# A change to a kernel

A Trainium2 kernel in raw Bass. Each change is traced through the code before it is run; then its result is given, and at the end why.

## The inputs

From the reference program:

~~~python
kernel_name = 'mk_adaln_d1_jaxref_r8_fc0b66'
~~~

The reference program's inputs, by name, type and shape:

~~~text
L0_attn_x: float32 [8, 1024, 128]
L0_attn_ln1_w: float32 [128]
L0_attn_ln1_b: float32 [128]
L0_attn_q_w: float32 [64, 128]
L0_attn_q_b: float32 [64]
L0_attn_k_w: float32 [64, 128]
L0_attn_k_b: float32 [64]
L0_attn_v_w: float32 [128, 128]
L0_attn_v_b: float32 [128]
L0_attn_o_w: float32 [128, 128]
L0_attn_o_b: float32 [128]
L0_attn_ln2_w: float32 [128]
L0_attn_ln2_b: float32 [128]
L0_attn_f1_w: float32 [512, 128]
L0_attn_f1_b: float32 [512]
L0_attn_f2_w: float32 [128, 512]
L0_attn_f2_b: float32 [128]
L0_ffn_gate_w: float32 [16, 128]
L0_ffn_gate_bias: float32 [16]
L0_ffn_w1: float32 [16, 64, 128]
L0_ffn_w2: float32 [16, 128, 64]
L0_ffn_w3: float32 [16, 64, 128]
L0_ffn_ws1: float32 [64, 128]
L0_ffn_ws2: float32 [128, 64]
L0_ffn_ws3: float32 [64, 128]
L0_c: float32 [8, 128]
L0_wmod: float32 [128, 768]
~~~

## The kernel

This version passes the check below. Parts that the changes do not touch are left out, as marked.

~~~python
from contextlib import ExitStack
import concourse.bass as bass
from concourse import mybir
F32 = mybir.dt.float32
F32R = mybir.dt.float32r
BF16 = mybir.dt.bfloat16
ALU = mybir.AluOpType
ACT = mybir.ActivationFunctionType
AX = mybir.AxisListType
P = 128
D = 128
F = 64
NSEQ = 8
STEPS = 8
TILES = 4
W = TILES * P
E = 16
NG = 4
UNITS = 8
ALLU = UNITS + 1
FC = 4
LN_EPS = 1e-5
ATTN_EPS = 1e-6
MASKED = -1e30
SENTINEL = -2e30
CHOSEN = 2e30
MLP_SLOT = 6
GA, SB, CB, GB = range(4)
ROW_SA, ROW_CA, ROW_GA = range(3)
def layer_kernel(nc, a):
    x_v = a["x"].rearrange("(q s t p) d -> q s p t d", q=2, s=STEPS, t=TILES)
    out_v = a["out"].rearrange("(q s t p) d -> q s p t d", q=2, s=STEPS, t=TILES)
    with ExitStack() as ctx:
        def sb(name, shape, dt=F32):
            return ctx.enter_context(nc.sbuf_tensor(name, shape, dt))
        def ps(name, shape):
            return ctx.enter_context(nc.psum_tensor(name, shape, F32))
        def sem(name):
            return ctx.enter_context(nc.semaphore(name))
# ... lines 40 to 46 left out
        f1b = sb("f1b", [P, FC])
        cT = sb("cT", [P, NSEQ])
        silu_c = sb("silu_c", [P, NSEQ])
        ob_row = sb("ob_row", [P, D])
        gb_row = sb("gb_row", [P, E])
# ... lines 52 to 54 left out
        gate_w = sb("gate_w", [P, E])
        modr = sb("modr", [P, 3, NSEQ, D])
        modc = sb("modc", [P, 4, NSEQ])
        gaf2b = sb("gaf2b", [P, NSEQ])
        bq = sb("bq", [P, 2])
        vb_row = sb("vb_row", [P, D])
# ... lines 61 to 91 left out
        x1 = sb("x1", [P, 2, TILES, D])
        un = sb("un", [P, 2, TILES, D])
        u2T_h = sb("u2T_h", [P, 2, W], F32R)
        u2T_l = sb("u2T_l", [P, 2, W], F32R)
# ... lines 96 to 100 left out
        X = sb("X", [P, 2, TILES, D])
# ... lines 102 to 136 left out
        psP = ps("psP", [P, 2, W])
        banks = [psA[:, :], psB[:, :], psC[:, :], psY[:, :], psR[:, 0, :], psR[:, 1, :], psP[:, 0, :], psP[:, 1, :]]
        GLO_POOL = (3, 5)
        def wait_glo(eng, s, i):
            mine = [k for k in range(2 * FC) if (k in GLO_POOL) == (i in GLO_POOL)]
            eng.wait_ge(g_lo_pool if i in GLO_POOL else g_lo_dve, len(mine) * s + mine.index(i) + 1)
        def yT_of(q):
            return psY[:, :] if q else psP[:, 1, :]
        scores, nums, kv = psP[:, :, 0:P], psR[:, :, 0:D + 1], psR[:, 0, D + 4:2 * D + 5]
        small_in, attn_in, moe_in = sem("small_in"), sem("attn_in"), sem("moe_in")
        s_silu, s_cb, s_modr_ps, s_modr_cp, s_modc_ps, s_setup = (
            sem(n) for n in ("c_silu", "c_spread", "modr_ps", "modr_copied", "modc_ps", "setup_step"))
        s_fold_ps, s_wvo, s_vb_ps, s_modr, s_weights, s_pool0 = (
            sem(n) for n in ("fold_ps", "wvo_ready", "vbias_ps", "modr_ready", "weights_ready", "pool_consts"))
        xa_in = [sem("xa_in0"), sem("xa_in1")]
# ... lines 152 to 165 left out
        S = {n: sem(n) for n in names}
# ... lines 167 to 172 left out
        ROUTE = 13
        def iterations(eng, iteration):
            iteration(None, 0, 1, 2)
            with eng.Fori(1, STEPS - 2) as t:
                iteration(t - 1, t, t + 1, t + 2)
            iteration(STEPS - 3, STEPS - 2, STEPS - 1, None)
            iteration(STEPS - 2, STEPS - 1, None, None)
            iteration(STEPS - 1, None, None, None)
        wait_value = {e.engine: e.alloc_register("wait_value") for e in (nc.sync, nc.tensor, nc.vector)}
        def stand_alone(eng, semaphore, value):
            if not isinstance(value, int):
                eng.reg_mov(wait_value[eng.engine], value)
                value = wait_value[eng.engine]
            eng.wait_ge(small_in, 16 * len(SMALL))
            eng.wait_ge(semaphore, value)
        row_order = sorted(range(NSEQ), key=lambda b: b % (NSEQ // 2))
        def seq(s, q):
            return s // 2 + NSEQ // 2 * q
        def wide(row, n=TILES):
            return row.unsqueeze(1).to_broadcast([P, n, row.shape[-1]])
        raw_w1, raw_w3, raw_w2 = X, Xo, h2T
        raw_f1, raw_f2 = g, gu
# ... lines 195 to 202 left out
        cspread = x1
        flat = lambda t3: t3[:, :, :, :].rearrange("p a b c -> p (a b c)")
        SMALL = [(cT[:, :], "cT"), (flat(wmod)[:, 0:6 * D], "wmod"), (vecs[:, :], "vecs"), (f1b[:, :], "f1b")]
        ATTN = [(raw_vw, "v_w"), (raw_owT, "o_wT"), (raw_qk[:, :], "qk_wT"), (ident[:, :], "ident"),
                (causal[:, :], "causal"), (carry[:, :], "carry"), (raw_f1[:, 0, :], "f1_wT"),
                (ob_row[:, :], "o_b_row"), (gb_row[:, :], "gate_b_row")]
        MOE = [(flat(raw_w1), "w1T"), (flat(raw_w3), "w3T"), (raw_w2[:, :, :].rearrange("p a b -> p (a b)"), "w2T"),
# ... lines 210 to 214 left out
        def _(sp):
            def rows_of(view, q, s):
                return view[q, bass.ds(s, 1), :, :, :].rearrange("o p t d -> (o p) t d")
            def load_x(dst, loaded, s):
                for q in range(2):
                    sp.dma_start(dst[:, q, :, :], rows_of(x_v, q, s)).then_inc(loaded[q], 16)
            def get(places, done):
                for dst, name in places:
                    sp.dma_start(dst, a[name]).then_inc(done, 16)
            get(SMALL, small_in)
            load_x(xa, xa_in, 0)
            get(ATTN, attn_in)
            get(MOE, moe_in)
            sp.wait_ge(u_ready, 2)
# ... lines 229 to 249 left out
        def _(pe):
            def product(out, w_h, w_l, x_h, x_l, start=True, stop=True):
                pe.matmul(out, w_h, x_h, start=start, stop=False)
                pe.matmul(out, w_l, x_h, start=False, stop=False)
                return pe.matmul(out, w_h, x_l, start=False, stop=stop)
            pe.wait_ge(small_in, 16 * len(SMALL))
            pe.wait_ge(s_cb, 1)
            wm = flat(wmod)
            for b in row_order:
                pe.matmul(banks[b][:, 0:3 * D], cspread[:, b // TILES, b % TILES, :], wm[:, 0:3 * D],
                          start=True, stop=True).then_inc(s_modr_ps, 1)
            pe.wait_ge(s_modr_cp, NSEQ)
            for j in range(4):
                last = pe.matmul(psA[:, j * NSEQ:(j + 1) * NSEQ], wm[:, (2 + j) * D:(3 + j) * D], silu_c[:, :],
                                 start=True, stop=True)
            last.then_inc(s_modc_ps, 1)
            pe.wait_ge(attn_in, 16 * len(ATTN))
            pe.matmul(psB[:, 0:D], raw_vw, raw_owT, start=True, stop=True)
            for k in range(2):
# ... lines 269 to 278 left out
            def transposes(bank, src, done):
                for t in range(TILES):
                    last = pe.transpose(bank[:, t * P:(t + 1) * P], src[:, t, :], ident[:, :])
                last.then_inc(done, 1)
            def p_transpose(p, q):
                pe.wait_ge(u1_ready, 2 * p + q + 1)
                if q == 0 and not (isinstance(p, int) and p == 0):
                    pe.wait_ge(sc_ready, TILES * p)
                transposes(psP[:, q, :], u1[:, q, :, :], u1T_ps)
            def p_v(p, q):
                pe.wait_ge(u1hi, 2 * p + q + 1)
                pe.wait_ge(u1lo, 2 * p + q + 1)
                for t in range(TILES):
                    cols = slice(t * P, (t + 1) * P)
                    last = product(psP[:, q, cols], u1T_h[:, q, cols], u1T_l[:, q, cols], wv_h[:, :], wv_l[:, :])
                last.then_inc(v_ps, 1)
            def p_qk(p, k):
                pe.wait_ge(v_ready, 2 * p + k + 1)
                for q in range(2):
                    last = product(psP[:, k, :], wqk_h[:, 2 * k + q, :], wqk_l[:, 2 * k + q, :],
                                   u1T_h[:, q, :], u1T_l[:, q, :], start=(q == 0), stop=(q == 1))
                last.then_inc(k_ps if k else q_ps, 1)
            def p_kt(p):
                pe.wait_ge(q_relu, p + 1)
                pe.wait_ge(kT_ready, p + 1)
                for t in range(TILES):
                    last = pe.transpose(psP[:, 0, t * P:(t + 1) * P], kT[:, t * P:(t + 1) * P], ident[:, :])
                last.then_inc(kt_ps, 1)
            def a_scores(c, s, t):
                if t == 0:
                    pe.wait_ge(qT_ready, s + 1)
                    pe.wait_ge(kT_ready, s + 1)
                    pe.wait_ge(kt_ready, s + 1)
                    pe.wait_ge(k_relu, s + 1)
                    if c is not None:
                        pe.wait_ge(out_ready, 2 * c + 1)
                else:
                    pe.wait_ge(sc_ready, TILES * s + t)
                cols = slice(t * P, (t + 1) * P)
                for q in range(2):
                    rows = slice(F * q, F * q + F)
                    last = pe.matmul(scores[:, q, :], kT[rows, cols], qT[rows, cols], start=True, stop=True)
                last.then_inc(sc_ps, 1)
            def a_sums(s, t):
                if t == 0:
                    pe.wait_ge(v_ready, 2 * s + 2)
                    pe.wait_ge(state_ready, s + 1)
                    if not (isinstance(s, int) and s == 0):
                        pe.wait_ge(tanh_done, s)
                        pe.wait_ge(combT_ready, s)
                else:
                    pe.wait_ge(x1_ready, TILES * s + t)
                for q in range(2):
                    rows = slice(F * q, F * q + F)
                    pe.matmul(kv[rows, :], kt[:, t, rows], v1[:, q, t, :], start=True, stop=True)
                pe.wait_ge(sc_ready, TILES * s + t + 1)
                if t:
                    pe.wait_ge(state_sum, TILES * s + t)
                cols = slice(t * P, (t + 1) * P)
                for q in range(2):
                    rows = slice(F * q, F * q + F)
                    pe.matmul(nums[:, q, :], scT[:, t % 2, q, :], v1[:, q, t, :], start=True, stop=False)
                    last = pe.matmul(nums[:, q, :], qT[rows, cols], state[rows, :], start=False, stop=True)
                last.then_inc(num_ps, 1)
            def a_transpose2(s, q):
                pe.wait_ge(u2b_ready if q else u2_ready, s + 1)
                transposes(psR[:, q, :], un[:, q, :, :], u2T_ps)
            def a_f1(c, s, i):
                q, j = i // FC, i % FC
# ... lines 348 to 358 left out
            def a_f2(s, i):
                q, j = i // FC, i % FC
                pe.wait_ge(g_hi, 2 * FC * s + i + 1)
                wait_glo(pe, s, i)
                product(psR[:, q, :], f2_h[:, j, :], f2_l[:, j, :], ghi[:, i % 3, :], glo[:, i % 3, :],
                        start=(j == 0), stop=(j == FC - 1)).then_inc(f2_ps, 1)
            def a_y2T(s, q):
                pe.wait_ge(y2_ready, 2 * s + q + 1)
                for t in range(TILES):
                    last = pe.transpose(psR[:, q, t * P:(t + 1) * P], y2[:, q, t * P:(t + 1) * P], ident[:, :])
                last.then_inc(y2T_ps, 1)
            def a_transpose3(s, q):
                pe.wait_ge(u3b_ready if q else u3_ready, s + 1)
                transposes(psR[:, q, :], un[:, q, :, :], u3T_ps)
            def a_gate(s):
                pe.wait_ge(h2_ready, 2 * s + 2)
                for k in range(8):
                    last = pe.matmul(psR[:, 0, k * E:(k + 1) * E], h2T[:, k // TILES, (k % TILES) * P:(k % TILES + 1) * P],
                                     gate_w[:, :], start=True, stop=True)
                last.then_inc(gate_ps, 1)
            def a_parts(s):
                stand_alone(pe, parts_ready, s + 1)
                wb = psR[:, 1, :].bitcast(BF16)
                for k in range(8):
                    last = pe.transpose(wb[0:3 * E, k * P:(k + 1) * P], parts[:, k, :], ident_b[:, :])
                last.then_inc(parts_ps, 1)
# ... lines 385 to 406 left out
            def c_comb(c, n):
                q, uu = n // ALLU, n % ALLU
                if uu == UNITS:
                    return
                if n == 0:
                    pe.wait_ge(combT_ready, c + 1)
                if n:
                    pe.wait_ge(hid_ready, 2 * ALLU * c + n)
                pe.matmul(psC[:, :], sel[:, uu, :], combT[:, q * W:(q + 1) * W], start=True, stop=True).then_inc(comb_ps, 1)
            def c_down(c, n, s):
                q, uu = n // ALLU, n % ALLU
                pe.wait_ge(hid_hi, 2 * ALLU * c + n + 1)
                pe.wait_ge(hid_lo, 2 * ALLU * c + n + 1)
                if n == ALLU:
                    pe.wait_ge(y_ready, 2 * c + 1)
                if n == 0 and s is None:
                    pe.wait_ge(out_ready, 2 * c)
                rows = slice(0, P) if uu < UNITS else slice(F, P)
                product(psY[:, :], w2_h[rows, uu, :], w2_l[rows, uu, :], hid_h[rows, n % 3, :], hid_l[rows, n % 3, :],
                        start=(uu == 0), stop=(uu == UNITS)).then_inc(w2_ps, 1)
            def c_yT(c, q):
                pe.wait_ge(y_ready, 2 * c + q + 1)
                if q == 0:
                    pe.wait_ge(k_relu, min(c + 3, STEPS) if isinstance(c, int) else c + 3)
                for t in range(TILES):
                    last = pe.transpose(yT_of(q)[:, t * P:(t + 1) * P], y[:, t * P:(t + 1) * P], ident[:, :])
                last.then_inc(yT_ps, 1)
            pe.wait_ge(s_weights, 1)
            for q in range(2):
                p_transpose(0, q)
            for q in range(2):
                p_v(0, q)
            for k in range(2):
                p_qk(0, k)
            p_kt(0)
            a_scores(None, 0, 0)
            a_scores(None, 0, 1)
            a_sums(0, 0)
            def iteration(c, s, p, m):
                for n in range(2 * ALLU + 2):
                    mlp = n == MLP_SLOT and s is not None
                    shared = n % ALLU == UNITS
                    if mlp:
                        if c is None:
                            pe.wait_ge(s_weights, 2)
                            pe.wait_ge(moe_in, 16 * len(MOE))
                        for i in range(2 * FC + 2):
                            if i < 2 * FC:
                                a_f1(c, s, i)
                            if c is not None and i == 1:
                                c_down(c, n - 2, s)
                            if c is not None and i == 2 * FC:
                                c_up(c, n, s)
                                c_comb(c, n)
                            if i >= 2:
                                a_f2(s, i - 2)
                    if s is not None and n == 18:
                        c_up(s, 0, None)
                    if p is not None and n == (17 if c is not None else 9):
                        p_kt(p)
                    if c is not None and shared:
                        c_down(c, n - 2, s)
                    if c is not None and 1 <= n < 2 * ALLU and not mlp:
                        c_up(c, n, s)
                    if s is not None and 1 <= n < TILES - 1:
                        a_scores(None, s, n + 1)
                    if p is not None and n == 3:
                        p_transpose(p, 0)
                        p_transpose(p, 1)
                    if s is not None and n == 7:
                        a_y2T(s, 0)
                        a_y2T(s, 1)
                    if c is not None and 1 <= n < 2 * ALLU and not mlp:
                        c_comb(c, n)
                    if s is not None and n == 11:
                        a_transpose3(s, 0)
                        a_transpose3(s, 1)
                    if s is not None and n == 12:
                        a_gate(s)
                    if p is not None and n == 5:
                        p_qk(p, 0)
                    if s is not None and n == 5:
                        a_transpose2(s, 0)
                        a_transpose2(s, 1)
                    if p is not None and n == 5:
                        p_qk(p, 1)
                    if p is not None and n == (2 * ALLU + 1 if c is not None else 13):
                        a_scores(None, p, 1)
                    if c is not None and n >= 2 and not shared and not mlp:
                        c_down(c, n - 2, s)
                    if s is not None and 1 <= n < TILES:
                        a_sums(s, n)
                    if p is not None and n == 4:
                        p_v(p, 0)
                        p_v(p, 1)
                    if c is not None and n == 12:
                        c_yT(c, 0)
                    if p is not None and n == (18 if c is not None else 11):
                        a_scores(c, p, 0)
                    if s is not None and n == 18:
                        a_parts(s)
                if s is not None:
                    c_comb(s, 0)
                if p is not None:
                    a_sums(p, 0)
                if c is not None:
                    c_yT(c, 1)
            iterations(pe, iteration)
        @block.scalar
        def _(act):
            act.wait_ge(small_in, 16 * len(SMALL))
            act.activation(silu_c[:, :], cT[:, :], ACT.Silu).then_inc(s_silu, 1)
            def normalise(dst, src, name, q):
                for t in range(TILES):
                    k = q * TILES + t
                    last = act.activation(dst[:, q, t, :], src[:, q, t, :], ACT.Identity, scale=rstd[name][:, k:k + 1],
                                          bias=shift[name][:, k:k + 1])
                return last
            def m_norm(m, q):
                act.wait_ge(shift_done["x"], m + 1)
                normalise(u, xa, "x", q).then_inc(u_ready, 1)
            def p_norm(p, q):
                act.wait_ge(shift_done["h"], p + 1)
                if not (isinstance(p, int) and p == 0):
                    act.wait_ge(kT_ready, p)
                normalise(u1, h, "h", q).then_inc(u1_ready, 1)
            def p_u1hi(p, q):
                act.wait_ge(u1T_ps, 2 * p + q + 1)
                act.activation(u1T_h[:, q, :], psP[:, q, :], ACT.Copy).then_inc(u1hi, 1)
            def p_exp(p, k):
                act.wait_ge(k_ps if k else q_ps, p + 1)
                act.activation((eQ, eK)[k].rearrange("p t d -> p (t d)"), psP[:, k, :], ACT.Exp, bias=bq[:, k:k + 1])
            def p_relu(p, k):
                if k == 0 and not (isinstance(p, int) and p == 0):
                    act.wait_ge(num_ps, TILES * p)
                act.activation((qT, kT)[k][:, :], psP[:, k, :], ACT.Relu, bias=bq[:, k:k + 1]).then_inc(k_relu if k else q_relu, 1)
            def p_kt(p):
                act.wait_ge(kt_ps, p + 1)
                act.activation(kt[:, :, :].rearrange("p t d -> p (t d)"), psP[:, 0, :], ACT.Copy).then_inc(kt_ready, 1)
            def a_norm2(s):
                act.wait_ge(shift_done["x1"], s + 1)
                normalise(un, x1, "x1", 1).then_inc(u2b_ready, 1)
            def a_norm3(s):
                act.wait_ge(shift_done["X"], s + 1)
                normalise(un, X, "X", 1).then_inc(u3b_ready, 1)
            def a_u2hi(s):
                act.wait_ge(u2T_ps, 2 * s + 1)
                act.activation(u2T_h[:, 0, :], psR[:, 0, :], ACT.Copy).then_inc(u2hi, 1)
            def a_gelu(s, i):
                act.wait_ge(f1_ps, 2 * FC * s + i + 1)
                if i >= 2:
                    act.wait_ge(g_hi, 2 * FC * s + i - 1)
                    wait_glo(act, s, i - 2)
                act.activation(gf[:, i % 2, :], (psA, psB)[i % 2][:, :], ACT.Gelu,
                               bias=f1bias[:, i % FC:i % FC + 1]).then_inc(gelu_done, 1)
            def a_y2(s, q):
                act.wait_ge(f2_ps, 2 * FC * s + FC * q + FC)
                b = seq(s, q)
                act.activation(y2[:, q, :], psR[:, q, :], ACT.Identity, scale=modc[:, GA, bass.ds(b, 1)],
                               bias=gaf2b[:, bass.ds(b, 1)]).then_inc(y2_ready, 1)
            def a_h2(s, q):
                act.wait_ge(u3T_ps, 2 * s + q + 1)
                b = seq(s, q)
                act.activation(h2T[:, q, :], psR[:, q, :], ACT.Identity, scale=modc[:, CB, bass.ds(b, 1)],
                               bias=modc[:, SB, bass.ds(b, 1)]).then_inc(h2_ready, 1)
            def a_tanh(s):
                act.wait_ge(gate_ps, s + 1)
                act.activation(th[:, :, :].rearrange("p k e -> p (k e)"), psR[:, 0, 0:8 * E], ACT.Tanh,
                               scale=0.5).then_inc(tanh_done, 1)
            def a_combT(s):
                act.wait_ge(parts_ps, s + 1)
                act.activation(combT[:, :], psR[0:3 * E, 1, :].bitcast(BF16), ACT.Copy).then_inc(combT_ready, 1)
            def c_silu(c, n):
                uu = n % ALLU
                act.wait_ge(w1_ps, 2 * ALLU * c + n + 1)
                if uu < UNITS:
                    act.activation(g[:, n % 2, :], psA[:, :], ACT.Silu).then_inc(silu_done, 1)
                else:
                    act.activation(g[F:P, n % 2, :], psC[0:F, :], ACT.Silu).then_inc(silu_done, 1)
            def c_hi(c, n):
                act.wait_ge(hid_ready, 2 * ALLU * c + n + 1)
                rows = slice(0, P) if n % ALLU < UNITS else slice(F, P)
                act.activation(hid_h[rows, n % 3, :], hid[rows, n % 3, :], ACT.Copy).then_inc(hid_hi, 1)
            def c_y(c, q):
                act.wait_ge(w2_ps, 2 * ALLU * c + ALLU * q + ALLU)
                act.activation(y[:, :], psY[:, :], ACT.Copy,
                               scale=modc[:, GB, bass.ds(seq(c, q), 1)]).then_inc(y_ready, 1)
# ... lines 594 to 652 left out
                        m_norm(m, 1)
                    if s is not None and n == 10:
                        a_norm3(s)
                    if s is not None and n == 11:
                        a_h2(s, 0)
                        a_h2(s, 1)
                    if s is not None and n == 12:
                        a_tanh(s)
                    if p is not None and n == (17 if c is not None else 10):
                        p_kt(p)
                    if s is not None and n == 18:
                        c_silu(s, 0)
                        a_combT(s)
                if c is not None:
                    c_y(c, 1)
            iterations(act, iteration)
        @block.gpsimd
        def _(pool):
            pool.memset(expo[:, :], -0.5).then_inc(s_pool0, 1)
            pool.memset(minus[:, :], -1.0).then_inc(s_pool0, 1)
            pool.memset(eps[:, :], LN_EPS).then_inc(s_pool0, 1)
            pool.wait_ge(s_pool0, 3)
            def inv_std(name, s):
                pool.wait_ge(mv_done[name], s + 1)
                pool.tensor_tensor(ve[name][:, :], mv[name][:, :, 1], eps[:, :], ALU.add).then_inc(ve_done[name], 1)
                pool.tensor_tensor(negm[name][:, :], mv[name][:, :, 0], minus[:, :], ALU.mult).then_inc(negm_done[name], 1)
                pool.wait_ge(ve_done[name], s + 1)
                pool.tensor_tensor(rstd[name][:, :], ve[name][:, :], expo[:, :], ALU.pow).then_inc(rstd_done[name], 1)
                pool.wait_ge(negm_done[name], s + 1)
                pool.wait_ge(rstd_done[name], s + 1)
                pool.tensor_tensor(shift[name][:, :], negm[name][:, :], rstd[name][:, :], ALU.mult).then_inc(shift_done[name], 1)
            def modrow(r, s, q):
                row = modr[:, r, bass.ds(seq(s, q), 1), :]
                return row.to_broadcast([P, TILES, D])
            def m_scale(m, q):
                pool.wait_ge(u_ready, 2 * m + q + 1)
                pool.tensor_tensor(u[:, q, :, :], u[:, q, :, :], modrow(ROW_CA, m, q), ALU.mult).then_inc(u_scaled, 1)
            def m_shift(m, q, halves=None):
                pool.wait_ge(u_scaled, halves or 2 * m + q + 1)
                pool.tensor_tensor(h[:, q, :, :], u[:, q, :, :], modrow(ROW_SA, m, q), ALU.add).then_inc(h_ready, 1)
            def p_hb(s, p, q):
                if s is not None:
                    pool.wait_ge(x1_ready, TILES * s + TILES)
                pool.tensor_tensor(hb[:, q, :, :], h[:, q, :, :], wide(ob_row[:, :]), ALU.add).then_inc(hb_ready, 1)
            def a_gate_x1(s, q):
                pool.wait_ge(x1_ready, TILES * s + TILES)
                pool.tensor_tensor(xg[:, q, :, :], x1[:, q, :, :], modrow(ROW_GA, s, q), ALU.mult).then_inc(x1_gated, 1)
            def a_mix(s, q):
                pool.wait_ge(x1_gated, 2 * s + q + 1)
                pool.wait_ge(xb_in[q], 16 * s + 16)
                pool.tensor_tensor(xg[:, q, :, :], xg[:, q, :, :], xb[:, q, :, :], ALU.add).then_inc(xg_ready, 1)
            def a_glo(s, i):
                pool.wait_ge(g_hi, 2 * FC * s + i + 1)
                pool.tensor_tensor(glo[:, i % 3, :], gf[:, i % 2, :], ghi[:, i % 3, :].bitcast(F32),
                                   ALU.subtract).then_inc(g_lo_pool, 1)
            def a_h2lo(s, q):
                pool.wait_ge(h2hi, 2 * s + q + 1)
                pool.tensor_tensor(h2_l[:, q, :], h2T[:, q, :], h2_h[:, q, :].bitcast(F32), ALU.subtract).then_inc(h2lo, 1)
            def c_lo(c, n):
                pool.wait_ge(hid_hi, 2 * ALLU * c + n + 1)
                pool.tensor_tensor(hid_l[:, n % 3, :], hid[:, n % 3, :], hid_h[:, n % 3, :].bitcast(F32),
                                   ALU.subtract).then_inc(hid_lo, 1)
            inv_std("x", 0)
            pool.wait_ge(s_modr, 1)
            m_scale(0, 0)
            m_shift(0, 0, halves=2)
            inv_std("h", 0)
            for q in range(2):
                p_hb(None, 0, q)
            inv_std("x", 1)
            pool.wait_ge(u1_ready, 2)
            for q in range(2):
                m_scale(1, q)
                m_shift(1, q)
            inv_std("h", 1)
            def iteration(c, s, p, m):
                for n in range(2 * ALLU + 2):
                    if c is not None and 1 <= n <= 2 * ALLU:
                        c_lo(c, n - 1)
                    if s is not None and n == 4:
                        inv_std("x1", s)
                    if s is not None and n == 5:
                        if c is None:
                            pool.wait_ge(s_modr, NSEQ // 2 + 1)
                        a_gate_x1(s, 0)
                    if s is not None and n == MLP_SLOT:
                        a_mix(s, 0)
                        a_glo(s, 3)
                        a_gate_x1(s, 1)
                        a_glo(s, 5)
                        a_mix(s, 1)
                    if p is not None and n == MLP_SLOT:
                        p_hb(s, p, 0)
                        p_hb(s, p, 1)
                    if m is not None and n == 7:
                        inv_std("x", m)
                    if s is not None and n == 9:
                        inv_std("X", s)
                    if m is not None and n == 10:
                        m_scale(m, 0)
                    if m is not None and n == 11:
                        m_shift(m, 0)
                    if m is not None and n == 12:
                        m_scale(m, 1)
                    if m is not None and n == 13:
                        m_shift(m, 1)
                    if s is not None and n == 16:
                        a_h2lo(s, 0)
                    if c is not None and n == 1:
                        a_h2lo(c, 1)
                if m is not None:
                    inv_std("h", m)
            iterations(pool, iteration)
        @block.vector
        def _(dve):
            link = [0]
            def chain(ins):
                link[0] += 1
                ins.then_inc(s_setup, 1)
                dve.wait_ge(s_setup, link[0])
            def bn(name, src, k):
                return dve.bn_stats(stats[name][:, k, :], src)
            def aggregate(name, s):
                stand_alone(dve, st_done[name], s + 1)
                for k in range(8):
                    last = dve.bn_aggr(mv[name][:, k, :], stats[name][:, k, :])
                last.then_inc(mv_done[name], 1)
            def normalise(dst, src, name, q):
                for t in range(TILES):
                    k = q * TILES + t
                    last = dve.tensor_scalar(dst[:, q, t, :], src[:, q, t, :], mv[name][:, k, 0:1],
                                             rstd[name][:, k:k + 1], ALU.subtract, ALU.mult)
                return last
            def m_stats(m, k):
                if k % TILES == 0:
                    dve.wait_ge(xa_in[k // TILES], 16 * m + 16)
                last = bn("x", xa[:, k // TILES, k % TILES, :], k)
                if k == 7:
                    last.then_inc(st_done["x"], 1)
            def p_stats(p, q, halves=None):
                dve.wait_ge(h_ready, halves or 2 * p + q + 1)
                for t in range(TILES):
                    last = bn("h", h[:, q, t, :], q * TILES + t)
                if q:
                    last.then_inc(st_done["h"], 1)
                    aggregate("h", p)
            def p_u1lo(p, q):
                dve.wait_ge(u1hi, 2 * p + q + 1)
                dve.tensor_tensor(u1T_l[:, q, :], psP[:, q, :], u1T_h[:, q, :].bitcast(F32), ALU.subtract).then_inc(u1lo, 1)
            def p_v(p, q):
                dve.wait_ge(v_ps, 2 * p + q + 1)
                dve.tensor_tensor(v1[:, q, :, 0:D], psP[:, q, :].rearrange("p (t d) -> p t d", t=TILES),
                                  wide(vb_row[:, :]), ALU.add).then_inc(v_ready, 1)
            def p_elu(p, k):
                dve.wait_ge(k_relu if k else q_relu, p + 1)
                dve.scalar_tensor_tensor(out=(qT, kT)[k][:, :], in0=(eQ, eK)[k].rearrange("p t d -> p (t d)"), scalar=1.0,
                                         in1=(qT, kT)[k][:, :], op0=ALU.min, op1=ALU.add).then_inc(kT_ready if k else qT_ready, 1)
            def a_mask(s, t):
                dve.wait_ge(sc_ps, TILES * s + t + 1)
                if t >= 2:
                    dve.wait_ge(num_ps, TILES * s + t - 1)
                dve.tensor_tensor(scT[:, t % 2, :, :], scores, wide(causal[:, :], 2), ALU.mult).then_inc(sc_ready, 1)
            def a_x1(s, t):
# ... lines 816 to 820 left out
                if t:
                    dve.wait_ge(state_sum, n - 1)
                dve.tensor_tensor(state[:, :], state[:, :], kv, ALU.add).then_inc(state_sum, 1)
                dve.tensor_scalar(den[:, t % 2, :], nums[:, :, D], ATTN_EPS, None, ALU.add).then_inc(den_ready, 1)
                dve.wait_ge(den_ready, n)
                dve.reciprocal(rden[:, t % 2, :], den[:, t % 2, :]).then_inc(rden_ready, 1)
                dve.wait_ge(rden_ready, n)
                for q in range(2):
                    last = dve.scalar_tensor_tensor(out=x1[:, q, t, :], in0=nums[:, q, 0:D], scalar=rden[:, t % 2, q:q + 1],
                                                    in1=hb[:, q, t, :], op0=ALU.mult, op1=ALU.add)
                last.then_inc(x1_ready, 1)
                if t == TILES - 1:
                    dve.wait_ge(state_sum, n)
                    dve.tensor_scalar(state[:, :], state[:, :], carry[:, bass.ds(s, 1)], None, ALU.mult).then_inc(state_ready, 1)
            def a_x1stats(s, t):
                dve.wait_ge(x1_ready, TILES * s + t + 1)
                for q in range(2):
                    last = bn("x1", x1[:, q, t, :], q * TILES + t)
                if t == TILES - 1:
                    last.then_inc(st_done["x1"], 1)
            def a_norm2(s):
                dve.wait_ge(rstd_done["x1"], s + 1)
                normalise(un, x1, "x1", 0).then_inc(u2_ready, 1)
            def a_u2hi(s):
                dve.wait_ge(u2T_ps, 2 * s + 2)
                dve.tensor_copy(u2T_h[:, 1, :], psR[:, 1, :]).then_inc(u2hi_dve, 1)
            def a_u2lo(s, q):
                dve.wait_ge(u2hi_dve if q else u2hi, s + 1)
                dve.tensor_tensor(u2T_l[:, q, :], psR[:, q, :], u2T_h[:, q, :].bitcast(F32), ALU.subtract).then_inc(u2lo, 1)
            def a_ghi(s, i):
                dve.wait_ge(gelu_done, 2 * FC * s + i + 1)
                dve.tensor_copy(ghi[:, i % 3, :], gf[:, i % 2, :]).then_inc(g_hi, 1)
                if i not in GLO_POOL:
                    dve.wait_ge(g_hi, 2 * FC * s + i + 1)
                    dve.tensor_tensor(glo[:, i % 3, :], gf[:, i % 2, :], ghi[:, i % 3, :].bitcast(F32),
                                      ALU.subtract).then_inc(g_lo_dve, 1)
            def a_X(s, q):
                dve.wait_ge(y2T_ps, 2 * s + q + 1)
                dve.wait_ge(xg_ready, 2 * s + q + 1)
                if q == 0 and not (isinstance(s, int) and s == 0):
                    dve.wait_ge(Xo_ready, 16 * s)
                dve.tensor_tensor(X[:, q, :, :], psR[:, q, :].rearrange("p (t d) -> p t d", t=TILES), xg[:, q, :, :],
                                  ALU.add).then_inc(X_ready, 1)
            def a_stats3(s, q):
                dve.wait_ge(X_ready, 2 * s + q + 1)
                for t in range(TILES):
                    last = bn("X", X[:, q, t, :], q * TILES + t)
                if q:
                    last.then_inc(st_done["X"], 1)
            def a_norm3(s):
                dve.wait_ge(rstd_done["X"], s + 1)
                normalise(un, X, "X", 0).then_inc(u3_ready, 1)
            def a_h2hi(s, q):
                dve.wait_ge(h2_ready, 2 * s + q + 1)
                dve.tensor_copy(h2_h[:, q, :], h2T[:, q, :]).then_inc(h2hi, 1)
            def a_route(s, link):
# ... lines 877 to 886 left out
                if link == 0:
                    dve.tensor_scalar(score[:, :, :], th[:, :, :], 0.5, 0.5, ALU.mult, ALU.add)
                    last = dve.scalar_tensor_tensor(out=biased[:, :, :], in0=th[:, :, :], scalar=0.5, in1=wide(gb_row[:, :], 8),
                                                    op0=ALU.mult, op1=ALU.add)
                elif link == 1:
                    last = dve.tensor_reduce(gmax[:, :], biased[:, :, :].rearrange("p k (g e) -> p (k g) e", g=NG), AX.X, ALU.max)
# ... lines 893 to 899 left out
                elif link == 5:
                    last = dve.tensor_reduce(rank[:, :], gt[:, :, :, :].rearrange("p k g e -> p (k g) e"), AX.X, ALU.add)
                elif link == 6:
                    last = dve.tensor_scalar(penalty[:, :, :].rearrange("p k g -> p (k g)"), rank[:, :], 1.5, MASKED,
                                             ALU.is_ge, ALU.mult)
                elif link == 7:
                    pen = penalty[:, :, :].unsqueeze(3).to_broadcast([P, 8, NG, E // NG])
                    last = dve.tensor_tensor(cand[:, :, 0:E].rearrange("p k (g e) -> p k g e", g=NG),
                                             biased[:, :, :].rearrange("p k (g e) -> p k g e", g=NG), pen, ALU.add)
                elif link == 8:
                    for k in range(8):
                        last = dve.max(top[:, k, :], cand[:, k, 0:E])
                elif link == 9:
                    last = dve.memset(top[:, :, 4:8], SENTINEL)
                elif link == 10:
                    for k in range(8):
                        last = dve.match_replace(marked[:, k, :], top[:, k, :], cand[:, k, :], CHOSEN)
                elif link == 11:
                    for dst in (comb[:, :, :], parts[:, :, 0:E]):
                        last = dve.scalar_tensor_tensor(out=dst, in0=marked[:, :, 0:E], scalar=CHOSEN / 2,
                                                        in1=score[:, :, :], op0=ALU.is_ge, op1=ALU.mult)
                elif link == 12:
                    for dst in (rest[:, :, :], parts[:, :, E:2 * E]):
                        last = dve.tensor_tensor(dst, comb[:, :, :], parts[:, :, 0:E], ALU.subtract)
                else:
                    last = dve.tensor_tensor(parts[:, :, 2 * E:3 * E], rest[:, :, :], parts[:, :, E:2 * E], ALU.subtract)
                    last.then_inc(parts_ready, 1)
                    return
                last.then_inc(route, 1)
            def c_gu(c, n):
                q, uu = n // ALLU, n % ALLU
                dve.wait_ge(silu_done, 2 * ALLU * c + n + 1)
                if uu == UNITS:
                    dve.tensor_tensor(hid[F:P, n % 3, :], psC[F:P, :], g[F:P, n % 2, :], ALU.mult).then_inc(hid_ready, 1)
                    return
                i = 2 * UNITS * c + UNITS * q + uu + 1
                dve.wait_ge(w3_ps, i)
                dve.tensor_tensor(gu[:, n % 2, :], psB[:, :], g[:, n % 2, :], ALU.mult).then_inc(gu_ready, 1)
            def c_hidden(c, n):
                q, uu = n // ALLU, n % ALLU
                if uu == UNITS:
                    return
                i = 2 * UNITS * c + UNITS * q + uu + 1
                dve.wait_ge(gu_ready, i)
                dve.wait_ge(comb_ps, i)
                dve.tensor_tensor(hid[:, n % 3, :], psC[:, :], gu[:, n % 2, :], ALU.mult).then_inc(hid_ready, 1)
            def c_out(c, q):
                dve.wait_ge(yT_ps, 2 * c + q + 1)
                dve.wait_ge(Xo_ready, 16 * c + 16)
                if isinstance(c, int) and c > 0:
                    dve.wait_ge(stored[q], 16 * c)
                dve.tensor_tensor(o[:, q, :, :], yT_of(q).rearrange("p (t d) -> p t d", t=TILES), Xo[:, q, :, :],
                                  ALU.add).then_inc(out_ready, 1)
            def split(hi, lo, src):
                chain(dve.tensor_copy(hi, src))
                return dve.tensor_tensor(lo, src, hi.bitcast(F32), ALU.subtract)
            def sign_of(v, sign):
                chain(dve.tensor_scalar(sign, v, 0.0, 2.0, ALU.is_ge, ALU.mult))
                chain(dve.tensor_scalar(sign, sign, 1.0, None, ALU.subtract))
            def clamp(v, sign):
                chain(dve.tensor_tensor(v, v, sign, ALU.mult))
                return dve.scalar_tensor_tensor(out=v, in0=v, scalar=0.25, in1=sign, op0=ALU.max, op1=ALU.mult)
            dve.memset(v1[:, :, :, D:D + 1], 1.0)
            dve.memset(cand[:, :, E:E + 4], SENTINEL)
            dve.memset(state[:, :], 0.0).then_inc(state_ready, 1)
            dve.wait_ge(s_silu, 1)
            dve.tensor_copy(flat(cspread).rearrange("p (b m) -> p b m", b=NSEQ),
                            silu_c[:, :].unsqueeze(2).to_broadcast([P, NSEQ, P])).then_inc(s_cb, 1)
            for k in range(8):
                m_stats(0, k)
            aggregate("x", 0)
            for i, b in enumerate(row_order):
                dve.wait_ge(s_modr_ps, i + 1)
                dve.tensor_copy(modr[:, :, b, :], banks[b][:, 0:3 * D].rearrange("p (r d) -> p r d", r=3)).then_inc(s_modr_cp, 1)
                if i % 2:
                    dve.wait_ge(s_modr_cp, i + 1)
                    for k in (b - NSEQ // 2, b):
                        last = dve.tensor_scalar(modr[:, ROW_CA, k, :], modr[:, ROW_CA, k, :], 1.0, None, ALU.add)
                    last.then_inc(s_modr, 1)
            row = lambda r: modr[:, r, :, :].rearrange("p b d -> p (b d)")
            modrow = lambda r: modr[:, r, NSEQ // 2:NSEQ // 2 + 1, :].to_broadcast([P, TILES, D])
            dve.wait_ge(s_modr, 1)
            dve.wait_ge(u_ready, 2)
            dve.tensor_tensor(u[:, 1, :, :], u[:, 1, :, :], modrow(ROW_CA), ALU.mult).then_inc(u_scaled, 1)
            dve.wait_ge(u_scaled, 2)
            dve.tensor_tensor(h[:, 1, :, :], u[:, 1, :, :], modrow(ROW_SA), ALU.add).then_inc(h_ready, 1)
            dve.wait_ge(small_in, 16 * len(SMALL))
            dve.wait_ge(s_fold_ps, 1)
            chain(dve.tensor_copy(wvo, psB[:, 0:D]))
            dve.tensor_copy(ln1b_sp, vecs[:, LN1B:LN1B + 1].to_broadcast([P, P]))
            dve.tensor_copy(vb_sp, vecs[:, VB:VB + 1].to_broadcast([P, P])).then_inc(s_wvo, 1)
            for q in range(2):
                p_stats(0, q, halves=2)
            dve.wait_ge(s_modc_ps, 1)
            dve.tensor_tensor(bq[:, :], psC[:, 0:2], vecs[:, QB:QB + 2], ALU.add)
            dve.tensor_tensor(f1bias[:, :], psY[:, 0:FC], f1b[:, :], ALU.add)
            chain(dve.tensor_copy(modc[:, :, :], psA[:, 0:4 * NSEQ].rearrange("p (j b) -> p j b", j=4)))
            dve.wait_ge(attn_in, 16 * len(ATTN))
            dve.tensor_scalar(gb_row[:, :], gb_row[:, :], 0.5, None, ALU.add)
            qk = raw_qk[:, :]
            chain(dve.tensor_scalar(qk, qk, vecs[:, LN1W:LN1W + 1], None, ALU.mult))
            split(wqk_h[:, :, :].rearrange("p a b -> p (a b)"), wqk_l[:, :, :].rearrange("p a b -> p (a b)"), qk)
            dve.wait_ge(s_vb_ps, 1)
            chain(dve.tensor_copy(vb_row[:, :], psR[:, 0, 0:D]))
            chain(dve.tensor_scalar(wvo, wvo, vecs[:, LN1W:LN1W + 1], None, ALU.mult))
            split(wv_h[:, :], wv_l[:, :], wvo).then_inc(s_weights, 1)
            for k in range(8):
                m_stats(1, k)
            aggregate("x", 1)
            def split_moe(hi, lo, src):
                return split(hi[:, 0:UNITS, :].rearrange("p a b -> p (a b)"), lo[:, 0:UNITS, :].rearrange("p a b -> p (a b)"), src)
            p_u1lo(0, 0)
            p_u1lo(0, 1)
            chain(dve.tensor_scalar(raw_f1[:, 0, :], raw_f1[:, 0, :], vecs[:, LN2W:LN2W + 1], None, ALU.mult))
            split(f1_h[:, :, :].rearrange("p a b -> p (a b)"), f1_l[:, :, :].rearrange("p a b -> p (a b)"), raw_f1[:, 0, :])
            chain(dve.tensor_scalar(modc[:, CB, :], modc[:, CB, :], 1.0, None, ALU.add))
            for gate in (GA, GB):
                sign_of(modc[:, gate, :], rank[:, 0:NSEQ])
                chain(clamp(modc[:, gate, :], rank[:, 0:NSEQ]))
            chain(dve.tensor_scalar(gaf2b[:, :], modc[:, GA, :], vecs[:, F2B:F2B + 1], None, ALU.mult))
            p_v(0, 0)
            dve.wait_ge(moe_in, 16 * len(MOE))
            split_moe(w1_h, w1_l, flat(raw_w1))
            p_v(0, 1)
            split_moe(w3_h, w3_l, flat(raw_w3))
            p_elu(0, 0)
            sign_of(row(ROW_GA), flat(un))
            p_elu(0, 1)
            split(f2_h[:, :, :].rearrange("p a b -> p (a b)"), f2_l[:, :, :].rearrange("p a b -> p (a b)"), raw_f2[:, 0, :])
            split(w1_h[:, UNITS, :], w1_l[:, UNITS, :], raw_sh[:, 0, 0:P])
            split(w2_h[F:P, UNITS, :], w2_l[F:P, UNITS, :], raw_sh[F:P, 1, 0:P])
            a_mask(0, 0)
            a_mask(0, 1)
            clamp(row(ROW_GA), flat(un)).then_inc(s_modr, 1)
            def rest_of_setup(n):
                if n == 0:
                    for q in range(2):
                        p_stats(1, q)
                elif n == 1:
                    split_moe(w2_h, w2_l, raw_w2[:, :, :].rearrange("p a b -> p (a b)")).then_inc(s_weights, 1)
            route_slots = {13: (0, 3), 14: (3, 6), 15: (6, 9), 16: (9, 11), 17: (11, 14)}
            def iteration(c, s, p, m):
                for n in range(2 * ALLU + 2):
                    if n == MLP_SLOT and s is not None:
                        for i in range(2 * FC):
                            a_ghi(s, i)
                            if m is not None:
                                m_stats(m, i)
                    links = list(range(*route_slots.get(n, (0, 0)))) if s is not None else []
                    if n == 2 * ALLU - 1:
                        while len(links) > 1:
                            a_route(s, links.pop(0))
                    if c is not None and 1 <= n < 2 * ALLU:
                        c_gu(c, n)
                    if s is not None and n == 8:
                        a_stats3(s, 1)
                    if s is not None and n == 9:
                        aggregate("X", s)
                    if s is not None and 1 <= n < TILES - 1:
                        a_mask(s, n + 1)
                    if links:
                        a_route(s, links.pop(0))
                    if c is not None and 1 <= n < 2 * ALLU:
                        c_hidden(c, n)
                    for link in links:
                        a_route(s, link)
                    if m is not None and n == MLP_SLOT:
                        aggregate("x", m)
                    if p is not None and n == 3:
                        p_u1lo(p, 0)
                        p_u1lo(p, 1)
                    if s is not None and n < TILES:
                        a_x1(s, n)
                        a_x1stats(s, n)
                        if n == TILES - 1:
                            aggregate("x1", s)
                        if c is None:
                            rest_of_setup(n)
                    if p is not None and n == 4:
                        p_v(p, 0)
                        p_v(p, 1)
                    if s is not None and n == 4:
                        a_norm2(s)
                    if s is not None and n == 5:
                        a_u2lo(s, 0)
                        a_u2hi(s)
                        a_u2lo(s, 1)
                    if s is not None and n == 7:
                        a_X(s, 0)
                        a_X(s, 1)
                        a_stats3(s, 0)
                    if p is not None and n == (11 if c is not None else 9):
                        p_elu(p, 0)
                        p_elu(p, 1)
                    if s is not None and n == 10:
                        a_norm3(s)
                    if c is not None and n == 1:
                        a_h2hi(c, 1)
                    if s is not None and n == 12:
                        a_h2hi(s, 0)
                    if c is not None and n == 12:
                        c_out(c, 0)
                    if m is not None and n == 17:
                        p_stats(m, 0)
                    if p is not None and n == (18 if c is not None else 12):
                        a_mask(p, 0)
                    if s is not None and n == 18:
                        c_gu(s, 0)
                    if m is not None and n == 18:
                        p_stats(m, 1)
                if p is not None:
                    a_mask(p, 1)
# ... lines 1112 to 1116 left out
def kernel(**inputs):
# ... lines 1118 to 1121 left out
    def get(name):
        return np.asarray(inputs["L0_" + name])
    qT, kT = get("attn_q_w").T, get("attn_k_w").T
    none = np.zeros_like(qT)
    two = lambda v: np.concatenate([v, v])
    vecs = [get("attn_ln1_w"), get("attn_ln1_b"), get("attn_ln2_w"), get("attn_ln2_b"), two(get("attn_q_b")),
            two(get("attn_k_b")), get("attn_v_b"), get("attn_f2_b")]
    chunks = lambda wT: wT.reshape(-1, P, wT.shape[1]).transpose(1, 0, 2).reshape(P, -1)
    w2 = get("ffn_w2").transpose(0, 2, 1).reshape(E * F, D)
    index = np.arange(P)
    group = np.arange(NG)
    spread = np.arange(3 * E)[:, None, None] % E == 2 * np.arange(UNITS)[:, None] + index // F
    arrays = {
# ... lines 1135 to 1146 left out
        "lower": np.tile((group < group[:, None]).astype(np.float32).reshape(1, -1), (P, 1)),
        "carry": np.tile((np.arange(STEPS) % 2 == 0).astype(np.float32), (P, 1)),
# ... lines 1149 to 1152 left out
    a = {n: nc.dram_tensor(f"in_{n}", v.shape, mybir.dt.from_np(v.dtype), kind="ExternalInput").ap()
# ... lines 1154 to 1156 left out
    a["out"] = nc.dram_tensor("out", arrays["x"].shape, F32, kind="ExternalOutput").ap()
# ... lines 1158 to 1161 left out
~~~

## The check

Each version is built for the chip and then run in the instruction-level simulator with its race detector on. The run must end, and the outputs must be finite and agree with the reference within bounds. A version can fail by a data race, a semaphore race, a deadlock, NaN or inf, wrong values, a read of memory that it has not written, or a refusal by the build. The simulator fills memory that was never written with NaN and refuses most reads of bytes that still belong to an earlier tile.

## Change 1, to the kernel above

~~~diff
--- before.py
+++ after.py
@@ -476,6 +476,8 @@
                     if s is not None and n == 7:
                         a_y2T(s, 0)
                         a_y2T(s, 1)
+                    if c is not None and n == ALLU:
+                        c_down(c, n - 2, s)
                     if c is not None and 1 <= n < 2 * ALLU and not mlp:
                         c_comb(c, n)
                     if s is not None and n == 11:
@@ -492,7 +494,7 @@
                         p_qk(p, 1)
                     if p is not None and n == (2 * ALLU + 1 if c is not None else 13):
                         a_scores(None, p, 1)
-                    if c is not None and n >= 2 and not shared and not mlp:
+                    if c is not None and n >= 2 and n != ALLU and not shared and not mlp:
                         c_down(c, n - 2, s)
                     if s is not None and 1 <= n < TILES:
                         a_sums(s, n)
@@ -717,6 +719,7 @@
             m_scale(0, 0)
             m_shift(0, 0, halves=2)
             inv_std("h", 0)
+            pool.wait_ge(attn_in, 16 * len(ATTN))
             for q in range(2):
                 p_hb(None, 0, q)
             inv_std("x", 1)
@@ -968,28 +971,31 @@
             for k in range(8):
                 m_stats(0, k)
             aggregate("x", 0)
-            for i, b in enumerate(row_order):
-                dve.wait_ge(s_modr_ps, i + 1)
-                dve.tensor_copy(modr[:, :, b, :], banks[b][:, 0:3 * D].rearrange("p (r d) -> p r d", r=3)).then_inc(s_modr_cp, 1)
-                if i % 2:
-                    dve.wait_ge(s_modr_cp, i + 1)
-                    for k in (b - NSEQ // 2, b):
-                        last = dve.tensor_scalar(modr[:, ROW_CA, k, :], modr[:, ROW_CA, k, :], 1.0, None, ALU.add)
-                    last.then_inc(s_modr, 1)
-            row = lambda r: modr[:, r, :, :].rearrange("p b d -> p (b d)")
+            def modulation_rows(pair):
+                for i in (2 * pair, 2 * pair + 1):
+                    b = row_order[i]
+                    dve.wait_ge(s_modr_ps, i + 1)
+                    dve.tensor_copy(modr[:, :, b, :], banks[b][:, 0:3 * D].rearrange("p (r d) -> p r d", r=3)).then_inc(s_modr_cp, 1)
+                dve.wait_ge(s_modr_cp, 2 * pair + 2)
+                for b in row_order[2 * pair:2 * pair + 2]:
+                    last = dve.tensor_scalar(modr[:, ROW_CA, b, :], modr[:, ROW_CA, b, :], 1.0, None, ALU.add)
+                last.then_inc(s_modr, 1)
+            for pair in range(NSEQ // 2 - 1):
+                modulation_rows(pair)
             modrow = lambda r: modr[:, r, NSEQ // 2:NSEQ // 2 + 1, :].to_broadcast([P, TILES, D])
             dve.wait_ge(s_modr, 1)
             dve.wait_ge(u_ready, 2)
             dve.tensor_tensor(u[:, 1, :, :], u[:, 1, :, :], modrow(ROW_CA), ALU.mult).then_inc(u_scaled, 1)
             dve.wait_ge(u_scaled, 2)
             dve.tensor_tensor(h[:, 1, :, :], u[:, 1, :, :], modrow(ROW_SA), ALU.add).then_inc(h_ready, 1)
+            modulation_rows(NSEQ // 2 - 1)
+            for q in range(2):
+                p_stats(0, q, halves=2)
             dve.wait_ge(small_in, 16 * len(SMALL))
             dve.wait_ge(s_fold_ps, 1)
             chain(dve.tensor_copy(wvo, psB[:, 0:D]))
             dve.tensor_copy(ln1b_sp, vecs[:, LN1B:LN1B + 1].to_broadcast([P, P]))
             dve.tensor_copy(vb_sp, vecs[:, VB:VB + 1].to_broadcast([P, P])).then_inc(s_wvo, 1)
-            for q in range(2):
-                p_stats(0, q, halves=2)
             dve.wait_ge(s_modc_ps, 1)
             dve.tensor_tensor(bq[:, :], psC[:, 0:2], vecs[:, QB:QB + 2], ALU.add)
             dve.tensor_tensor(f1bias[:, :], psY[:, 0:FC], f1b[:, :], ALU.add)
@@ -1023,14 +1029,15 @@
             p_v(0, 1)
             split_moe(w3_h, w3_l, flat(raw_w3))
             p_elu(0, 0)
-            sign_of(row(ROW_GA), flat(un))
+            gate_a = modr[:, ROW_GA, :, :].rearrange("p b d -> p (b d)")
+            sign_of(gate_a, flat(un))
             p_elu(0, 1)
             split(f2_h[:, :, :].rearrange("p a b -> p (a b)"), f2_l[:, :, :].rearrange("p a b -> p (a b)"), raw_f2[:, 0, :])
             split(w1_h[:, UNITS, :], w1_l[:, UNITS, :], raw_sh[:, 0, 0:P])
             split(w2_h[F:P, UNITS, :], w2_l[F:P, UNITS, :], raw_sh[F:P, 1, 0:P])
             a_mask(0, 0)
             a_mask(0, 1)
-            clamp(row(ROW_GA), flat(un)).then_inc(s_modr, 1)
+            clamp(gate_a, flat(un)).then_inc(s_modr, 1)
             def rest_of_setup(n):
                 if n == 0:
                     for q in range(2):
~~~

### Trace

1. The hunks in order.
 - PE, n == ALLU (9): `c_down(c, 7)` is issued before `c_comb(c, 9)` (psY, `hid_h`/`hid_l` slot 1). The later call gains `n != ALLU`.
 - GpSimd setup: `pool.wait_ge(attn_in, 16 * len(ATTN))` before `p_hb(None, 0, q)`.
 - VectorE setup: the modr loop becomes `modulation_rows(pair)`. Pairs 0 to 2 come first, pair 3 after the h half. `p_stats(0, q, halves=2)` moves ahead of `s_fold_ps`, and `row` goes.
 - VectorE: `gate_a` replaces `row(ROW_GA)` twice.

2. PE order at trip n=9. Does every unit still run once and in order? `shared` is n % 9 == 8. n=8 issues `c_down(c, 6)` early, n=9 issues 7 through the new line and the old place is now barred, n=10 issues 8. MLP_SLOT is 6, so `mlp` never touches n=9. The psY group still runs uu = 0..8, with start at 0 and stop at 8. Then n=11 issues unit 9 with its `y_ready` wait. At n=17 and n=18 nothing changes. Count and order hold.

3. Can the earlier `c_down(c, 7)` block on something behind it? It waits `hid_hi >= 18c+8` and `hid_lo >= 18c+8`. Those need `hid_ready` 18c+8, from `c_hidden(c, 7)`, whose comb product `c_comb(c, 7)` was issued at n=7. GpSimd issues `c_lo(c, 7)` at its n=8, ahead of `inv_std("X", s)` at n=9. `c_comb(c, 9)` is the one PE instruction that was overtaken. The first printed consumer of its product is `c_hidden(c, 9)`, later in VectorE order than `c_hidden(c, 7)`. `c_up(c, 9)` is still ahead of both, so ScalarE can do `c_silu(c, 9)` even if its hidden order puts that before `c_hi(c, 7)`. No cycle appears here.

4. PSUM on this move: `c_comb(c, 9)` overwrites psC and keeps `hid_ready >= 18c+9`, which is the shared unit's read of `psC[F:P, :]`. `c_down` writes only psY. Slot 7 % 3 = 1 of `hid` is refilled by unit 10, later on every queue, and `c_down` now reads it sooner. Banks and slots are as safe as before.

5. The modr loop. `row_order` = [0, 4, 1, 5, 2, 6, 3, 7]. Pair 0 waits `s_modr_ps` 1 and 2, copies rows 0 and 4, waits `s_modr_cp` 2, adds 1.0 to rows 0 and 4 and raises `s_modr` to 1. Pair 1 does rows 1, 5 with waits 3, 4 and 4. Pair 3 does rows 3, 7 with waits 7, 8 and 8, giving `s_modr` 4. The former `(b - NSEQ // 2, b)` named the same rows. The clamp raises it to 5, matching GpSimd's `NSEQ // 2 + 1`.

6. Who reads modr while pair 3 is absent? VectorE's `modrow` uses row 4 and GpSimd's `m_scale(0, 0)` row 0. Both wait `s_modr >= 1`. `m_scale(1, q)` uses seq(1, q) = 0 and 4, also pair 0. GpSimd first wants row 1 for m=2 at n=10, after its wait for 5 at n=5. It wants rows 3 and 7 later still.

7. Does deferring pair 3 make a cycle? PE holds at `s_modr_cp` NSEQ = 8. Before pair 3 VectorE needs `u_ready` 2, which comes from `shift_done["x"]`, which comes from `aggregate("x", 0)`, already issued. It then needs `u_scaled` 2: its own increment plus `m_scale(0, 0)`. Neither needs PE past its eight modr products. Banks 3 (psY) and 7 (psP[:, 1]) hold their rows meanwhile, and the PE write after them is behind `s_modr_cp` 8. No collision, no hang.

8. `p_stats(0, q, halves=2)` waits `h_ready >= 2`: one from VectorE's add, one from `m_shift(0, 0, halves=2)`. Then `st_done["h"]` 1, and `aggregate` waits on it through `stand_alone`. The `chain` counter is untouched, since `p_stats` raises no `s_setup`. The same-engine statistics read has its wait, which the Trainium skill's VectorE page asks for.

9. What did the old position order in passing? `s_fold_ps` follows PE's `pe.wait_ge(attn_in, ...)`, so `mv_done["h"]` formerly implied that `ob_row` had landed. `p_hb` reads `wide(ob_row[:, :])` with no wait of its own in the s None case. Is that read now open? The new GpSimd wait asks 16 * 9 = 144, the total of all nine ATTN transfers, with no other printed increments on `attn_in`. By the DMA page a full count means landed data. SP issues those loads before its first wait, so this cannot stall. Closed by that line.

10. Other effects of early `mv_done["h"]`: hb (GpSimd) can be written while PE is in the modc or fold products, reading `wmod`, `raw_vw`, `raw_owT`. Do these share bytes? The placements are in left-out lines and cannot be judged. `raw_qk` and the vb products were already unordered with hb in the passing version, so they are disjoint. PE's modr products reading `cspread` (x1) finish before pair 3's wait of 8. A share of wmod or raw_vw with hb stays possible, unseen.

11. u1 goes to `p_transpose(0, q)`, still behind `s_weights` 1. `m_scale(1, q)` still needs `u_ready` 3, hence `aggregate("x", 1)` late in VectorE order, and h is overwritten only after `u1_ready` 2 and `u_scaled` 3. Does hb read h before that? It does: in `inv_std("x", 1)`, before `m_shift(1, q)`, GpSimd waits for increments of its own work issued after `p_hb`.

12. `gate_a` is the same view, 8 * 128 = 1024 columns against `flat(un)` with 1024. Its rows 3 and 7 were copied under `s_modr_cp` 8. No printed line after the deletion uses `row(`. `modulation_rows(3)` leaves its CA addition unwaited on VectorE, but the later VectorE work touches ROW_GA only.

13. Weighing: the printed lines leave every moved access ordered. The riskiest new access is `p_hb(None, 0, q)` reading `ob_row`, closed by `pool.wait_ge(attn_in, 16 * len(ATTN))`. The remaining doubt is an unseen overlay of setup weights on hb, which would be a data race. The forecast is that the version passes.

Verdict before the run: it passes the check (chance of passing: 76 in 100).

### Result

The version passed the check.

## Why change 1 passed

A near version failed with a data race:

~~~text
RaceCondition: Single-core race (core 0)
READ(ob_row) without proper synchronization with prior op WRITE(ob_row) that updates attn_in to 128, but this READ only waited on attn_in >= 0. The prior op is SDMA packets on HWDGE queue of SP (qSPDynamicHW) engines 0,1,2,3,4,5,6,7,8,9,10,11,12,13,14,15 (#13 on engine 0).
Prior Instruction I-65 :  SP DMACopy out=[dt.float32@ob_row_set:[[128, 128], [1, 128]]] in=[dt.float32@in_o_b_set:[[0, 128], [1, 128]]] queue=qSPDynamicHW mode=Copy oob_is_err=True cce_op=AluOpType.bypass single_packet=False ant_dge_precooked=True  update:S[attn_in]+=16
[cut]
~~~

From that version to this one:

~~~diff
--- before.py
+++ after.py
@@ -720,4 +720,5 @@
             m_shift(0, 0, halves=2)
             inv_std("h", 0)
+            pool.wait_ge(attn_in, 16 * len(ATTN))
             for q in range(2):
                 p_hb(None, 0, q)
~~~

The risky place is GpSimd's first `p_hb(None, 0, q)`, which reads `wide(ob_row[:, :])`. With `s` None, `p_hb` has no wait of its own. In the passing kernel VectorE reached `p_stats(0, q, halves=2)` only after `dve.wait_ge(s_fold_ps, 1)`. PE issues the first fold product after `pe.wait_ge(attn_in, 16 * len(ATTN))`. So `mv_done["h"]`, awaited inside `inv_std("h", 0)`, also implied that `ob_row` had landed.

The change moves `p_stats` ahead of `s_fold_ps` and breaks that chain. The added `pool.wait_ge(attn_in, 16 * len(ATTN))` replaces it: nine transfers, 144.

The near version lacks only that line. Its message names READ(ob_row) against the SP DMA writing it, with the read having "only waited on attn_in >= 0". `ob_row` is the eighth ATTN entry, hence "updates attn_in to 128".

The rule comes from the message: a read of DMA-written bytes must be ordered after that DMA's write. The DMA page adds that only the full count shows landed data. All nine transfers share one semaphore, and waiting for their total covers each of them.

On a chip. No chip run of this version is shown, and a pass in the simulator leaves that open.

The trace in hindsight. The forecast was right. Step 9 decided it: "formerly implied that `ob_row` had landed", with the total 16 * 9 = 144 recounted. The near version's message confirms that the old path no longer protects the read. Step 10 rested on left-out placements; under the checker, the pass settles its doubt about `wmod` or `raw_vw` sharing bytes with hb. Step 3 argued around the unprinted ScalarE order of `c_hi`; the run shows no deadlock from the earlier `c_down(c, 7)`.

To carry over. When a statistics step is moved ahead of a semaphore wait, list what its completion implied to other engines, here that a DMA-loaded row had landed, and check that each such reader is still ordered after the full DMA count, by its own wait or by another chain.
